# A change to a kernel

A Trainium2 kernel in raw Bass. Each change is traced through the code before it is run; then its result is given, and at the end why.

## The inputs

From the reference program:

~~~python
kernel_name = 'mk_seq_postln_d1_jaxref_r8_54e6e2'
_drawn_inputs = setup_inputs
def setup_inputs(seed: int=0):
    np.random.seed(seed)
    _w = jnp.asarray
    def _L0_attn_setup():
        import jax, jax.numpy as jnp
        import numpy as np
        DT_MIN, DT_MAX = (0.001, 0.1)
        CHUNK = 64
        key = jax.random.key(seed)
        ks = jax.random.split(key, 8)
        b, L, D = (2, 512, 128)
        d_inner, d_state, nheads, K = (256, 128, 32, 4)
        conv_dim = d_inner + 2 * d_state
        d_in_proj = 2 * d_inner + 2 * d_state + nheads
        f32 = jnp.float32
        return {'x': jax.random.normal(ks[0], (b, L, D), f32), 'in_proj_w': jax.random.normal(ks[1], (d_in_proj, D), f32) * D ** (-0.5), 'conv_w': jax.random.normal(ks[2], (conv_dim, K), f32) * 0.3, 'conv_b': jnp.zeros((conv_dim,), f32), 'dt_bias': jax.random.normal(ks[3], (nheads,), f32) * 0.5, 'A_log': jnp.log(jax.random.uniform(ks[4], (nheads,), f32, 1.0, 16.0)), 'D_skip': jnp.ones((nheads,), f32), 'norm_w': jnp.ones((d_inner,), f32), 'out_proj_w': jax.random.normal(ks[5], (D, d_inner), f32) * d_inner ** (-0.5), 'ln_w': jnp.ones((D,), f32), 'ln_b': jnp.zeros((D,), f32)}
    _L0_attn_in = _L0_attn_setup()
    def _L0_ffn_setup():
        import jax, jax.numpy as jnp
        import numpy as np
        B, S, H, I, E, K = (4, 256, 128, 344, 4, 2)
        key = jax.random.key(seed)
        ks = jax.random.split(key, 8)
        inv_h = 1.0 / np.sqrt(H)
        inv_i = 1.0 / np.sqrt(I)
        return {'x': jax.random.normal(ks[0], (B, S, H), jnp.float32), 'gate_w': jax.random.normal(ks[1], (E, H), jnp.float32) * inv_h, 'eg': jax.random.normal(ks[2], (E, I, H), jnp.float32) * inv_h, 'eu': jax.random.normal(ks[3], (E, I, H), jnp.float32) * inv_h, 'ed': jax.random.normal(ks[4], (E, H, I), jnp.float32) * inv_i, 'sg': jax.random.normal(ks[5], (I, H), jnp.float32) * inv_h, 'su': jax.random.normal(ks[6], (I, H), jnp.float32) * inv_h, 'sd': jax.random.normal(ks[7], (H, I), jnp.float32) * inv_i}
    _L0_ffn_in = _L0_ffn_setup()
    _d = {'L0_attn_x': _L0_attn_in['x'], 'L0_attn_in_proj_w': _L0_attn_in['in_proj_w'], 'L0_attn_conv_w': _L0_attn_in['conv_w'], 'L0_attn_conv_b': _L0_attn_in['conv_b'], 'L0_attn_dt_bias': _L0_attn_in['dt_bias'], 'L0_attn_A_log': _L0_attn_in['A_log'], 'L0_attn_D_skip': _L0_attn_in['D_skip'], 'L0_attn_norm_w': _L0_attn_in['norm_w'], 'L0_attn_out_proj_w': _L0_attn_in['out_proj_w'], 'L0_attn_ln_w': _L0_attn_in['ln_w'], 'L0_attn_ln_b': _L0_attn_in['ln_b'], 'L0_ffn_gate_w': _L0_ffn_in['gate_w'], 'L0_ffn_eg': _L0_ffn_in['eg'], 'L0_ffn_eu': _L0_ffn_in['eu'], 'L0_ffn_ed': _L0_ffn_in['ed'], 'L0_ffn_sg': _L0_ffn_in['sg'], 'L0_ffn_su': _L0_ffn_in['su'], 'L0_ffn_sd': _L0_ffn_in['sd']}
    _x0 = _d['L0_attn_x']
    _d['L0_attn_x'] = jax.random.normal(jax.random.fold_in(jax.random.key(seed), 1), (8, 256, 128), dtype=_x0.dtype)
    del _x0
    return _d
def setup_inputs(seed=0):
    import zlib
    import numpy as np
    out = dict(_drawn_inputs(seed))
    spreads = {'L0_attn_conv_b': (0.0, 0.1),
     'L0_attn_D_skip': (1.0, 0.2),
     'L0_attn_norm_w': (1.0, 0.2),
     'L0_attn_ln_w': (1.0, 0.2),
     'L0_attn_ln_b': (0.0, 0.1)}
    factors = {}
    for name, (base, spread) in spreads.items():
        noise = np.random.default_rng([zlib.crc32(name.encode()), seed]).standard_normal(out[name].shape)
        drawn = base * np.exp(spread * noise) if base else spread * noise
        out[name] = jnp.asarray(drawn.astype(out[name].dtype))
    for name, factor in factors.items():
        out[name] = (out[name] * factor).astype(out[name].dtype)
    return out
~~~

## The kernel

This version passes the check below. Parts that the changes do not touch are left out, as marked.

~~~python
from contextlib import ExitStack
import numpy as np
import concourse.bass as bass
from concourse import mybir
F32 = mybir.dt.float32
F32R = mybir.dt.float32r
ALU = mybir.AluOpType
ACT = mybir.ActivationFunctionType
P = 128
NB, L, D = 8, 256, 128
NT = L // P
Q = 64
NC = L // Q
NH, HD = 32, 8
DI = NH * HD
NP = NH // 2
K = 4
DT_MIN, DT_MAX = 0.001, 0.1
EPS = 1e-5
E, I = 4, 344
NE = E + 1
HC = [(0, 128), (128, 128), (256, 88)]
BT = 512
NBLK = NB * L // BT
NR = 64 + 4 * NC
PADW = 96 * NH // 4
class Batch:
    def __init__(self, k, par, half):
        self.k, self.par, self.half = k, par, half
        self.first = isinstance(k, int) and k == 0
        self.early = isinstance(k, int) and k < 2
def mamba_moe(nc, a, out):
    with ExitStack() as ctx:
        def sb(name, shape, dt=F32):
            return ctx.enter_context(nc.sbuf_tensor(name, shape, dt))
        def sem(name):
            return ctx.enter_context(nc.semaphore(name))
        def view(t, part, nparts, off, dims):
            row = 1
            for n in t.shape[1:]:
                row *= n
            return bass.AP(t, part * row + off, [[row, nparts], *dims])
        sums_d = [nc.dram_tensor(f"sums_d{p}", [64, NC, Q], F32, kind="Internal").ap() for p in range(2)]
        bank = [ctx.enter_context(nc.psum_tensor(f"bank{i}", [P, 512], F32)) for i in range(8)]
# ... lines 45 to 83 left out
        wd = sb("wd", [P, NE, len(HC), D])
# ... lines 85 to 118 left out
        yv = sb("yv", [P, 2, L])
# ... lines 120 to 144 left out
        lg = sb("lg", [P, NB * NT, E])
# ... lines 146 to 155 left out
        s_sua = sem("setup_scalar")
        s_sup = sem("setup_pool")
# ... lines 158 to 210 left out
        s_kp = sem("x1_kept")
        s_x1p = sem("x1t_in_psum")
        s_x1f = sem("x1t_copied")
        s_x1l = sem("x1t_low")
        s_lp = sem("logits_in_psum")
        s_lg = sem("logits_kept")
        s_gp = sem("gate_in_psum")
        s_uo = sem("up_in_psum")
        s_si = sem("gate_silu")
        s_h = sem("hidden_ready")
        s_dn = sem("hidden_used")
        s_ye = sem("expert_in_psum")
        s_cb = sem("comb_steps")
        s_ac = sem("acc_steps")
        s_f2 = sem("final_stats")
        s_fp = sem("final_rsqrt")
        s_fo = sem("final_ready")
        s_out = sem("stored")
        sg, hh = cw_b, th
# ... lines 230 to 234 left out
        NTT = NB * NT
        cmx = sb("cmx", [P, NTT])
        cex = sb("cex", [P, NTT, E])
        csm = sb("csm", [P, NTT])
        crc = sb("crc", [P, NTT])
        cpr = sb("cpr", [P, NTT, E])
        cge = sb("cge", [P, 6, NTT])
        crk = sb("crk", [P, NTT, E])
        csl = sb("csl", [P, NTT, E])
        cts = sb("cts", [P, NTT])
        comb = sb("comb", [P, NTT, E])
        block = ctx.enter_context(nc.Block())
        N_W = 9
        N_PS = 3
        @block.sync
        def _(sp):
            def load_x(b):
                at, once = (x if isinstance(x, int) else sp.snap(x) for x in (b.k * (D * L), b.k - 1))
                if not b.early:
                    sp.wait_ge(s_xh, once)
                    sp.wait_ge(s_xl, once)
                    sp.wait_ge(s_x2x, once)
                sp.dma_start(xTf[:, b.par, :], bass.AP(a["xT"].tensor, at, [[L, D], [1, L]])).then_inc(s_xin[b.par], 16)
                sp.dma_start(xtok[:, b.par, :, :], bass.AP(a["x"].tensor, at, [[D, P], [P * D, NT], [1, D]])).then_inc(s_xin[b.par], 16)
# ... lines 259 to 290 left out
            for c, (h0, hn) in enumerate(HC):
                sp.dma_start(wd[0:hn, 0:E, c, :], a["edT"][:, h0:h0 + hn, :].rearrange("e i d -> i e d")).then_inc(s_w2, 16)
                sp.dma_start(wd[0:hn, E, c, :], a["sdT"][h0:h0 + hn, :]).then_inc(s_out if c == len(HC) - 1 else s_w2, 16)
            flatten(Batch(1, 1, 0))
            sp.wait_ge(s_sua, 6)
            sp.wait_ge(s_sup, 1)
            sp.dma_start(gu_f[:, 0:E * I], a["euT"]).then_inc(s_up, 16)
            sp.dma_start(gu_f[:, E * I:], a["suT"]).then_inc(s_up, 16)
            def body(b, nxt, nxt2, prv):
                if nxt2:
                    load_x(nxt2)
                if nxt and not nxt.early:
                    flatten(nxt)
            body(Batch(0, 0, 0), Batch(1, 1, 0), Batch(2, 0, 1), None)
            with sp.Fori(0, 2) as i:
                body(Batch(2 * i + 1, 1, i), Batch(2 * i + 2, 0, i + 1), Batch(2 * i + 3, 1, i + 1), Batch(2 * i, 0, i))
                body(Batch(2 * i + 2, 0, i + 1), Batch(2 * i + 3, 1, i + 1), Batch(2 * i + 4, 0, i + 2), Batch(2 * i + 1, 1, i))
            body(Batch(5, 1, 2), Batch(6, 0, 3), Batch(7, 1, 3), Batch(4, 0, 2))
            body(Batch(6, 0, 3), Batch(7, 1, 3), None, Batch(5, 1, 2))
            with sp.Fori(0, NBLK) as n:
                sp.wait_ge(s_fo, 4 * n + 4)
                sp.dma_start(out[bass.ds(n * BT, BT), :].rearrange("(t p) d -> p t d", p=P), fo[:, :, :]).then_inc(s_out, 16)
            sp.wait_ge(s_out, 16 * (NBLK + 1))
        def schedule(pieces, eng):
            def body(b, nxt, prv):
                pieces(b, nxt, prv)
            b = [Batch(k, k % 2, k // 2) for k in range(NB)]
            body(None, b[0], None)
            body(b[0], b[1], None)
            with eng.Fori(0, NB // 2 - 1) as i:
                k0, k1, k2, k3 = (Batch(2 * i + n, n % 2, i + n // 2) for n in range(4))
                body(k1, k2, k0)
                body(k2, k3, k1)
            body(b[7], None, b[6])
            body(None, None, b[7])
        @block.tensor
        def _(pe):
            def mm3(dst, hi, lo, rhi, rlo, first, last):
                pe.matmul(dst, hi, rhi, start=first, stop=False)
                pe.matmul(dst, hi, rlo, start=False, stop=False)
                return pe.matmul(dst, lo, rhi, start=False, stop=last)
            def dt_proj(b):
                pe.wait_ge(s_xh, b.k + 1)
                pe.wait_ge(s_xl, b.k + 1)
                if b.first:
                    pe.wait_ge(s_su, 2)
                    pe.wait_ge(s_sua, 2)
                else:
                    pe.wait_ge(s_pad, 4 * b.k)
                    pe.wait_ge(s_xd, 2 * b.k)
                h, l = xTh[b.par][:, K - 1:], xTl[b.par][:, K - 1:]
                mm3(ps_a[0:64, 0:L], w_hi[:, 256:320], w_lo[:, 256:320], h, l, True, True).then_inc(s_dtp, 1)
            def conv(b, dst, chunks):
                for m, ch in enumerate(chunks):
                    o = dst[:, m * L:(m + 1) * L]
                    for t in range(K):
                        c = slice(ch * P, ch * P + P)
                        mm3(o, cv_hi[:, t, c], cv_lo[:, t, c], xTh[b.par][:, t:t + L], xTl[b.par][:, t:t + L], t == 0, False)
                    ins = pe.matmul(o, cb_r[:, ch * P:ch * P + P], ones_r[:, :], start=False, stop=True)
                ins.then_inc(s_xp, 1)
            def x_proj(b):
                if b.first:
                    pe.wait_ge(s_su, 8)
                    pe.wait_ge(s_sua, 4)
                    pe.wait_ge(s_ps, N_PS)
                else:
                    pe.wait_ge(s_pad, 4 * b.k - 2)
                    pe.wait_ge(s_xd, 2 * b.k - 1)
                conv(b, ps_b, (0, 1))
            def bc_proj(b):
                if b.first:
                    pe.wait_ge(s_su, 9)
                    pe.wait_ge(s_sua, 5)
                pe.wait_ge(s_td, b.k + 1)
                conv(b, ps_a, (2, 3))
            def z_proj(b):
                pe.wait_ge(s_sl, 3 * b.k + 1)
                h, l = xTh[b.par][:, K - 1:], xTl[b.par][:, K - 1:]
                for m in range(2):
                    c = slice(m * P, m * P + P)
                    ins = mm3(ps_b[:, m * L:(m + 1) * L], w_hi[:, c], w_lo[:, c], h, l, True, True)
                ins.then_inc(s_xp, 1)
            def turn_dt(b):
                pe.wait_ge(s_sl, 3 * b.k + 2)
# ... lines 375 to 379 left out
                for c in range(1, NC):
                    pe.transpose(ps_a[:, c * 64:c * 64 + 64], dd2[:, c, :, :].rearrange("h a q -> h (a q)"), ident[0:64, 0:64])
                pe.matmul(ps_a[:, 256:320], ones32[:, :], ddiag[:, :, :], start=True, stop=True).then_inc(s_ddp, 1)
            def turn_b(b):
                pe.wait_ge(s_sl, 3 * b.k + 3)
                pe.matmul(ps_b[0:Q, 0:P], bc[b.par][:, 0, 0:Q], ident[:, :], start=True, stop=True)
                for c in range(1, 3):
                    ins = pe.transpose(ps_b[0:Q, c * P:c * P + P], bc[b.par][:, 0, c * Q:c * Q + Q], ident[:, :])
                ins.then_inc(s_btp, 1)
# ... lines 389 to 397 left out
            def turn_x(b):
                pe.wait_ge(s_bt, b.k + 1)
                pe.wait_ge(s_x2, 2 * (b.k + 1))
                for c in range(NC):
                    dst = ps_b if c < 2 else ps_a
                    if c == 2:
                        pe.wait_ge(s_eb, b.k + 1)
                    for m in range(2):
                        ins = pe.transpose(dst[:, (c % 2) * DI + m * P:(c % 2) * DI + (m + 1) * P],
                                           xs2[:, m, c, :, :].rearrange("h a q -> h (a q)"), ident[:, :])
                    if c % 2:
                        ins.then_inc(s_xtp, 1)
            def g_of(b):
                pe.wait_ge(s_b2, b.k + 1)
                for c in range(NC):
                    ins = pe.matmul(ps_gl[:, c * Q:c * Q + Q], b2[:, c, :, :].rearrange("h a q -> h (a q)"),
                                    bc[b.par][:, 1, c * Q:c * Q + Q], start=True, stop=True)
                ins.then_inc(s_g, 1)
# ... lines 416 to 446 left out
            def y_out(b):
                for c in range(1, NC):
                    pe.wait_ge(s_s, 3 * b.k + c)
                    for m in range(2):
                        ins = pe.matmul(ps_yo[:, m * L + c * Q:m * L + c * Q + Q], st[:, c - 1, m * P:(m + 1) * P],
                                        bc[b.par][:, 1, c * Q:c * Q + Q], start=True, stop=True)
                ins.then_inc(s_yo, 1)
            def project(b):
                pe.wait_ge(s_sq, b.k + 1)
                pe.wait_ge(s_y, 5 * (b.k + 1))
                pe.wait_ge(s_s, 3 * (b.k + 1))
                for t in range(NT):
                    for m in range(2):
                        pe.matmul(ps_so[:, t * D:(t + 1) * D], yf[:, m, t * P:(t + 1) * P], wo[:, m, :], start=(m == 0), stop=(m == 1))
                for t in range(NT):
                    for m in range(2):
                        ins = pe.matmul(ps_so[:, 256 + t:257 + t], ysq[:, m, t * P:(t + 1) * P], ones[:, 0:1], start=(m == 0), stop=(m == 1))
                ins.then_inc(s_op, 1)
            def turn_x1(b):
                pe.wait_ge(s_x1, 2 * (b.k + 1))
                if b.k is not None and not (isinstance(b.k, int) and b.k == 7):
                    pe.wait_ge(s_gm, b.k + 2)
                for t in range(NT):
                    ins = pe.transpose(ps_gl[:, t * P:(t + 1) * P], x1c[:, b.par, t, :], ident[:, :])
                ins.then_inc(s_x1p, 1)
            def logits(b):
                pe.wait_ge(s_x1f, 2 * (b.k + 1))
                for t in range(NT):
                    ins = pe.matmul(ps_gl[:, 256 + t * E:256 + (t + 1) * E], x1Tf[:, t * P:(t + 1) * P], gw[:, :], start=True, stop=True)
                ins.then_inc(s_lp, 1)
            def pieces(b, nxt, prv):
                if b:
                    g_of(b)
                    seg(b, 0)
                    seg(b, 1)
                if prv:
                    project(prv)
                if nxt:
                    dt_proj(nxt)
                    x_proj(nxt)
                if b:
                    y_in(b, 0)
                    seg(b, 2)
                    y_in(b, 1)
                    seg(b, 3)
                if nxt:
                    bc_proj(nxt)
                if b:
                    y_in(b, 2)
                    seg(b, 4)
                    state(b, 0)
                    y_in(b, 3)
                    seg(b, 5)
                if nxt:
                    z_proj(nxt)
                if prv:
                    turn_x1(prv)
                if b:
                    state(b, 1)
                    y_in(b, 4)
                    seg(b, 6)
                    y_in(b, 5)
                    seg(b, 7)
                    state(b, 2)
                if prv:
                    logits(prv)
                if nxt:
                    turn_dt(nxt)
                    turn_b(nxt)
                if b:
                    y_in(b, 6)
                    y_in(b, 7)
                    y_out(b)
                if nxt:
                    spread_exp(nxt)
                    turn_x(nxt)
            pe.wait_ge(s_su, 1)
            schedule(pieces, pe)
            pe.wait_ge(s_sua, 7)
            pe.wait_ge(s_lg, NB)
            pe.wait_ge(s_sup, 2)
            pe.wait_ge(s_x1l, NB)
            steps = [(e, c) for e in ([E] + list(range(E))) for c in range(len(HC))]
            NS = len(steps)
            def up(n, s):
                e, c = steps[s]
                h0, hn = HC[c]
                w = slice(e * I + h0, e * I + h0 + hn)
                xh, xl = x1h[:, bass.ds(n * BT, BT)], x1l[:, bass.ds(n * BT, BT)]
                g, u = bank[s % 3], bank[3 + s % 3]
                if s >= 3:
                    pe.wait_ge(s_h, n * NS + s - 2)
                mm3(g[0:hn, :], g_hi[:, w], g_lo[:, w], xh, xl, True, True).then_inc(s_gp, 1)
                mm3(u[0:hn, :], u_hi[:, w], u_lo[:, w], xh, xl, True, True).then_inc(s_uo, 1)
            def down(n, s):
                e, c = steps[s]
                hn = HC[c][1]
                o = s // len(HC)
                pe.wait_ge(s_h, n * NS + s + 1)
                if c == 0:
                    pe.wait_ge(s_ac, n * 17 + 1 + (1 + 4 * (o - 2) if o >= 2 else 0))
                for t in range(4):
                    ins = pe.matmul(bank[6 + o % 2][:, t * D:(t + 1) * D], hh[0:hn, s % 3, t * P:(t + 1) * P], wd[0:hn, e, c, :],
                                    start=(c == 0 and t == 0), stop=(c == len(HC) - 1), skip_group_check=True)
                ins.then_inc(s_dn, 1)
            with pe.Fori(0, NBLK) as n:
                for s in range(NS + 2):
                    if s < NS:
                        up(n, s)
                    if s >= 2:
                        down(n, s - 2)
        @block.scalar
        def _(act):
            for r in range(2):
                act.dma_start(alog[32 * r:32 * r + 32, :], a["alog"]).then_inc(s_ws, 16)
                act.dma_start(dtb[32 * r:32 * r + 32, :], a["dtb"]).then_inc(s_ws, 16)
                act.dma_start(cw_b[:, :, 256 * r:256 * r + 256], a["cwT"][:, 256 * r:256 * r + 256].rearrange("(o k) c -> o k c", o=1).broadcast_to([P, K, 256])).then_inc(s_wc, 16)
# ... lines 564 to 566 left out
            act.wait_ge(s_ws, 16 * 7)
            act.activation(aexp[:, :], alog[:, :], ACT.Exp).then_inc(s_sua, 1)
            act.wait_ge(s_su, 1)
            act.activation(w_hi[:, :], w_cv[:, :], ACT.Copy).then_inc(s_sua, 1)
            act.activation(cb_s[:, :], cb_f, ACT.Copy, scale=0.5).then_inc(s_sua, 1)
            def setup_conv():
                for m in range(2):
                    act.wait_ge(s_su, 4 + m)
                    act.activation(cv_hi[:, :, m * 256:m * 256 + 256], cw_b[:, :, m * 256:m * 256 + 256], ACT.Copy).then_inc(s_sua, 1)
            def setup_rows():
                act.wait_ge(s_w, 16 * N_W)
                for p in range(2):
                    act.activation(neg[p][64:NR, :, :, :].rearrange("r c h q -> r (c h q)"), ones4_f[64:NR, :, :].rearrange("r c n -> r (c n)"),
                                   ACT.Copy).then_inc(s_sr, 1)
                    act.activation(mov[p][0:64, :], sel_f, ACT.Copy).then_inc(s_sr, 1)
                act.activation(selE[:, :], selE_f, ACT.Copy).then_inc(s_sr, 1)
            def x_high(b):
                act.wait_ge(s_xin[b.par], 32 * (b.half + 1))
                if not b.early:
                    act.wait_ge(s_xp, 3 * (b.k - 1))
                act.activation(xTh[b.par][:, K - 1:], xTf[:, b.par, :], ACT.Copy).then_inc(s_xh, 1)
            def dt_tanh(b):
                act.wait_ge(s_dtp, b.k + 1)
                if b.first:
                    act.wait_ge(s_su, 3)
                else:
                    act.wait_ge(s_dt, 3 * b.k - 2)
                act.activation(tdt[:, :], ps_a[0:64, 0:L], ACT.Tanh, bias=dtb_h[:, 0:1], scale=0.5).then_inc(s_td, 1)
            def silu_tanh(b, n, src):
                act.wait_ge(s_xp, 3 * b.k + n + 1)
                if not b.first:
                    act.wait_ge(s_sl, 3 * (b.k - 1) + n + 1)
                act.activation(th[:, n, :], src[:, :], ACT.Tanh).then_inc(s_th, 1)
# ... lines 600 to 639 left out
            def decays(b, n):
                act.wait_ge(s_sg, 8 * b.k + n + 1)
                if not (b.first and n < 2):
                    act.wait_ge(s_m, 8 * b.k + n - 1)
                act.activation(ee[:, n % 2, :], ps_seg[n % 2][:, :], ACT.Exp).then_inc(s_e, 1)
            def y_square(b):
                act.wait_ge(s_y, 5 * (b.k + 1))
                if not b.first:
                    act.wait_ge(s_op, b.k)
                act.activation(ysq[:, :, :], yf[:, :, :], ACT.Square).then_inc(s_sq, 1)
            def x1_turned(b):
                act.wait_ge(s_x1p, b.k + 1)
                act.activation(x1Tf[:, :], ps_gl[:, 0:L], ACT.Copy).then_inc(s_x1f, 1)
                act.activation(x1h[:, bass.ds(b.k * L, L)], ps_gl[:, 0:L], ACT.Copy).then_inc(s_x1f, 1)
            def keep_logits(b):
                act.wait_ge(s_lp, b.k + 1)
                act.activation(lg[:, bass.ds(b.k * NT, NT), :], ps_gl[:, 256:256 + NT * E], ACT.Copy).then_inc(s_lg, 1)
            def pieces(b, nxt, prv):
                if nxt:
                    x_high(nxt)
                    if nxt.first:
                        setup_conv()
                if b:
                    decays(b, 0)
                    decays(b, 1)
                if nxt:
                    dt_tanh(nxt)
                    if nxt.first:
                        setup_rows()
                if b:
                    decays(b, 2)
                if nxt:
                    silu_tanh(nxt, 0, ps_b)
                if b:
                    decays(b, 3)
                if nxt:
                    exps(nxt)
                    silu_tanh(nxt, 1, ps_a)
                    double(nxt, "x")
                if b:
                    decays(b, 4)
                    decays(b, 5)
                if nxt:
                    silu_tanh(nxt, 2, ps_b)
                    double(nxt, "b")
                    double(nxt, "dt")
                if prv:
                    x1_turned(prv)
                if b:
                    decays(b, 6)
                    decays(b, 7)
                if prv:
                    keep_logits(prv)
                if nxt:
                    copies(nxt)
                if b:
                    y_square(b)
            def once():
                act.wait_ge(s_gu, 32)
                act.activation(g_hi[:, :], gu_f[:, :], ACT.Copy).then_inc(s_sua, 1)
            b = [Batch(k, k % 2, k // 2) for k in range(NB)]
            pieces(None, b[0], None)
            once()
            pieces(b[0], b[1], None)
            act.wait_ge(s_up, 32)
            act.activation(u_hi[:, :], gu_f[:, :], ACT.Copy).then_inc(s_sua, 1)
            with act.Fori(0, NB // 2 - 1) as i:
                k0, k1, k2, k3 = (Batch(2 * i + n, n % 2, i + n // 2) for n in range(4))
                pieces(k1, k2, k0)
                pieces(k2, k3, k1)
            pieces(b[7], None, b[6])
            pieces(None, None, b[7])
            act.wait_ge(s_cb, 2)
            act.activation(cex[:, :, :], cpr[:, :, :], ACT.Exp).then_inc(s_sua, 1)
            NS = NE * len(HC)
            with act.Fori(0, NBLK) as n:
                for s in range(NS):
                    hn = HC[s % 3][1]
                    act.wait_ge(s_gp, n * NS + s + 1)
                    if s >= 3:
                        act.wait_ge(s_h, n * NS + s - 2)
                    act.activation(sg[0:hn, s % 3, :], bank[s % 3][0:hn, :], ACT.Silu).then_inc(s_si, 1)
        @block.vector
        def _(dve):
            dve.wait_ge(s_wi, 16 * 3)
            dve.tensor_scalar(w_cv[:, 256:320], w_raw[:, 768:832], 1.0, None, ALU.mult)
            dve.tensor_scalar(w_cv[:, 0:256], w_raw[:, 0:256], 0.5, None, ALU.mult).then_inc(s_su, 1)
            dve.wait_ge(s_sua, 2)
            dve.tensor_tensor(w_lo[:, :], w_cv[:, :], w_hi[:, :].bitcast(F32), ALU.subtract).then_inc(s_su, 1)
            dve.wait_ge(s_ws, 16 * 7)
            dve.tensor_scalar(dtb_h[:, :], dtb[:, :], 0.5, None, ALU.mult)
            dve.tensor_scalar(aneg[:, :], aexp[:, :], -1.0, None, ALU.mult).then_inc(s_su, 1)
            dve.wait_ge(s_wc, 16 * 3)
            for m in range(2):
                dve.scalar_tensor_tensor(out=cw_b[:, :, m * 256:m * 256 + 256], in0=cw_b[:, :, m * 256:m * 256 + 256], scalar=0.5,
                                         in1=view(x1, 0, P, 256 + m * 256, [[0, K], [1, 256]]), op0=ALU.mult, op1=ALU.mult).then_inc(s_su, 1)
            dve.tensor_scalar(cb_h, cb_f, hilo[:, 1:2], 0.5, ALU.mult, ALU.mult).then_inc(s_su, 1)
            dve.wait_ge(s_sua, 4)
            dve.tensor_tensor(cv_lo[:, :, 0:256], cw_b[:, :, 0:256], cv_hi[:, :, 0:256].bitcast(F32), ALU.subtract).then_inc(s_su, 1)
            dve.wait_ge(s_su, 6)
            dve.scalar_tensor_tensor(out=cb_r[:, :], in0=cb_s[:, :].bitcast(F32), scalar=hilo[:, 0:1], in1=cb_h, op0=ALU.mult, op1=ALU.add).then_inc(s_su, 1)
            dve.wait_ge(s_sua, 5)
            dve.tensor_tensor(cv_lo[:, :, 256:512], cw_b[:, :, 256:512], cv_hi[:, :, 256:512].bitcast(F32), ALU.subtract).then_inc(s_su, 1)
            def dt_chain(b):
                dve.wait_ge(s_td, b.k + 1)
                if not b.first:
                    dve.wait_ge(s_ddp, b.k)
                dve.tensor_scalar(dd[:, :], tdt[:, :], (DT_MAX - DT_MIN) / 2, (DT_MAX + DT_MIN) / 2, ALU.mult, ALU.add).then_inc(s_dt, 1)
                dve.wait_ge(s_dt, 3 * b.k + 1)
                dve.tensor_scalar(dA[:, :], dd[:, :], aneg[:, 0:1], None, ALU.mult).then_inc(s_dt, 1)
# ... lines 750 to 754 left out
                if b.first:
                    dve.wait_ge(s_w, 16 * N_W)
                dve.tensor_tensor_scan(acum[:, :], reset[:, :], dA[:, :], 0.0, ALU.mult, ALU.add).then_inc(s_dt, 1)
            def silu(b, n, src, dst):
                dve.wait_ge(s_th, 3 * b.k + n + 1)
# ... lines 760 to 766 left out
                dve.scalar_tensor_tensor(out=dst[b.par][:, :, :].rearrange("p a l -> p (a l)"), in0=th[:, n, :], scalar=1.0,
                                         in1=src[:, :], op0=ALU.add, op1=ALU.mult).then_inc(s_sl, 1)
            def pad_x(b, g):
                src = ps_b if g == 0 else ps_a
                dve.wait_ge(s_xtp, 2 * b.k + g + 1)
                if g == 0:
                    dve.wait_ge(s_ddt, b.k + 1)
                    if b.first:
                        dve.wait_ge(s_pz, 1)
                    else:
                        dve.wait_ge(s_yd, 8 * b.k)
                        dve.wait_ge(s_st, 3 * b.k)
                for h2 in range(2):
                    dve.tensor_tensor(view(xpad, 64 * h2, 64, 2 * g * PADW + 8 * h2, [[PADW, 2], [48, NP], [1, HD]]),
                                      view(src, 64 * h2, 64, 8 * h2, [[DI, 2], [16, NP], [1, HD]]),
                                      view(ddt, 64 * h2, 64, 2 * g * 64 + h2, [[64, 2], [2, NP], [0, HD]]),
                                      ALU.mult).then_inc(s_pad, 1)
                n = 2 if g == 0 else 1
                dve.tensor_tensor(view(xdd, 0, 64, 2 * g * DI, [[DI, n], [HD, NH], [1, HD]]),
                                  view(src, 0, 64, 0, [[DI, n], [HD, NH], [1, HD]]),
                                  view(ddt, 0, 64, 2 * g * 64 + 32, [[64, n], [1, NH], [0, HD]]),
                                  ALU.mult).then_inc(s_xd, 1)
            def g_mask(b):
                dve.wait_ge(s_g, b.k + 1)
                if not b.first:
                    dve.wait_ge(s_m, 8 * b.k)
                dve.tensor_tensor(gm[:, :, :], view(ps_gl, 0, P, 0, [[Q, NC], [1, Q]]), view(tril, 0, P, 0, [[0, NC], [1, Q]]),
                                  ALU.mult).then_inc(s_gm, 1)
# ... lines 795 to 830 left out
            def norm_a(b):
                dve.wait_ge(s_op, b.k + 1)
                for t in range(NT):
                    dve.bn_stats(bn[:, t, :], ps_so[:, t * D:(t + 1) * D]).then_inc(s_ln, 1)
                dve.wait_ge(s_ln, 11 * b.k + 2)
                dve.tensor_scalar(m1[:, :], ps_so[:, 256:256 + NT], EPS / DI, EPS * EPS, ALU.mult, ALU.add).then_inc(s_ln, 1)
                for t in range(NT):
                    dve.bn_aggr(mv[:, t, :], bn[:, t, :]).then_inc(s_ln, 1)
                dve.wait_ge(s_ln, 11 * b.k + 5)
                dve.tensor_tensor(w1[:, :], mv[:, :, 1], m1[:, :], ALU.add).then_inc(s_ln, 1)
            def norm_b(b):
                dve.wait_ge(s_pw, 2 * b.k + 1)
                for t in range(NT):
                    dve.tensor_scalar(an[:, t, :], ps_so[:, t * D:(t + 1) * D], mv[:, t, 0:1], s1[:, t:t + 1], ALU.subtract, ALU.mult).then_inc(s_ln, 1)
                dve.wait_ge(s_ln, 11 * b.k + 8)
                dve.tensor_tensor(an[:, :, :], an[:, :, :], view(lnw, 0, P, 0, [[0, NT], [1, D]]), ALU.mult).then_inc(s_ln, 1)
                dve.wait_ge(s_ln, 11 * b.k + 9)
                dve.wait_ge(s_xx, b.k + 1)
                dve.tensor_tensor(rr[:, :, :], an[:, :, :], xx[:, b.par, :, :], ALU.add).then_inc(s_ln, 1)
            def norm_c(b):
                dve.wait_ge(s_ln, 11 * b.k + 10)
                for t in range(NT):
                    dve.bn_stats(bn2[:, t, :], rr[:, t, :]).then_inc(s_f2, 1)
                dve.wait_ge(s_f2, 5 * b.k + 2)
                dve.memset(pause[:, :], 0.0)
                for t in range(NT):
                    dve.bn_aggr(mv2[:, t, :], bn2[:, t, :]).then_inc(s_f2, 1)
                dve.wait_ge(s_f2, 5 * b.k + 4)
                dve.tensor_scalar(w2[:, :], mv2[:, :, 1], EPS, None, ALU.add).then_inc(s_f2, 1)
            def norm_d(b):
                dve.wait_ge(s_pw, 2 * b.k + 2)
                for t in range(NT):
                    dve.tensor_scalar(x1c[:, b.par, t, :], rr[:, t, :], mv2[:, t, 0:1], s2[:, t:t + 1], ALU.subtract, ALU.mult).then_inc(s_x1, 1)
                dve.memset(m1[:, 0:1], 0.0).then_inc(s_ln, 1)
            def pieces(b, nxt, prv):
                if b:
                    g_mask(b)
                    m_of(b, 0)
                if prv:
                    norm_a(prv)
                if b:
                    m_of(b, 1)
                if nxt:
                    dt_chain(nxt)
                if prv:
                    norm_b(prv)
                if b:
                    m_of(b, 2)
                if nxt:
                    silu(nxt, 0, ps_b, xs)
                if prv:
                    norm_c(prv)
                if b:
                    m_of(b, 3)
                    state(b, 0)
                if prv:
                    norm_d(prv)
                if nxt:
                    silu(nxt, 1, ps_a, bc)
                if b:
                    m_of(b, 4)
                    state(b, 1)
                    m_of(b, 5)
                if nxt:
                    silu(nxt, 2, ps_b, sz)
                if b:
                    m_of(b, 6)
                    state(b, 2)
                    m_of(b, 7)
                    y_of(b)
                if nxt:
                    pad_x(nxt, 0)
                    pad_x(nxt, 1)
            schedule(pieces, dve)
            dve.wait_ge(s_lg, NB)
            steps = 0
            def did(ins):
                nonlocal steps
                steps += 1
                ins.then_inc(s_cb, 1)
                dve.wait_ge(s_cb, steps)
            def over_e(t):
                return view(t, 0, P, 0, [[1, NTT], [0, E]])
            did(dve.tensor_reduce(cmx[:, :], lg[:, :, :], mybir.AxisListType.X, ALU.max))
            did(dve.tensor_tensor(cpr[:, :, :], lg[:, :, :], over_e(cmx), ALU.subtract))
            dve.wait_ge(s_sua, 8)
            did(dve.tensor_reduce(csm[:, :], cex[:, :, :], mybir.AxisListType.X, ALU.add))
            did(dve.reciprocal(crc[:, :], csm[:, :]))
            did(dve.tensor_tensor(cpr[:, :, :], cex[:, :, :], over_e(crc), ALU.mult))
            pairs = [(f, g) for f in range(E) for g in range(f + 1, E)]
            for n, (f, g) in enumerate(pairs):
                did(dve.tensor_tensor(cge[:, n, :], cpr[:, :, f], cpr[:, :, g], ALU.is_ge))
            for e in range(E):
                did(dve.memset(crk[:, :, e], float(E - 1 - e)))
                for n, (f, g) in enumerate(pairs):
                    if e in (f, g):
                        did(dve.tensor_tensor(crk[:, :, e], crk[:, :, e], cge[:, n, :], ALU.add if e == g else ALU.subtract))
            did(dve.scalar_tensor_tensor(out=csl[:, :, :], in0=crk[:, :, :], scalar=1.5, in1=cpr[:, :, :], op0=ALU.is_lt, op1=ALU.mult))
            did(dve.tensor_reduce(cts[:, :], csl[:, :, :], mybir.AxisListType.X, ALU.add))
            did(dve.tensor_scalar(csm[:, :], cts[:, :], 1e-20, None, ALU.add))
            did(dve.reciprocal(crc[:, :], csm[:, :]))
            dve.tensor_tensor(comb[:, :, :], csl[:, :, :], over_e(crc), ALU.mult).then_inc(s_ac, 1)
            NS = NE * len(HC)
            dve.wait_ge(s_kp, NB)
            def hidden(n, s):
                hn = HC[s % 3][1]
                dve.wait_ge(s_si, n * NS + s + 1)
                dve.wait_ge(s_uo, n * NS + s + 1)
                if s >= 3:
                    dve.wait_ge(s_dn, n * NS + s - 2)
                dve.tensor_tensor(hh[0:hn, s % 3, :], sg[0:hn, s % 3, :], bank[3 + s % 3][0:hn, :], ALU.mult).then_inc(s_h, 1)
            def add_expert(n, o):
                dve.wait_ge(s_dn, n * NS + 3 * o + 3)
                ps = bank[6 + o % 2]
                if o == 0:
                    dve.tensor_tensor(yv[:, :, :].rearrange("p a l -> p (a l)"), ps[:, :],
                                      x1[:, bass.ds(n * 4, 4), :].rearrange("p t d -> p (t d)"), ALU.add).then_inc(s_ac, 1)
                    return
                dve.wait_ge(s_ac, 17 * n + 2 + 4 * (o - 1))
                for t in range(4):
                    dve.scalar_tensor_tensor(out=acc[:, t, :], in0=ps[:, t * D:(t + 1) * D], scalar=comb[:, bass.ds(n * 4 + t, 1), o - 1],
                                             in1=acc[:, t, :], op0=ALU.mult, op1=ALU.add).then_inc(s_ac, 1)
            with dve.Fori(0, NBLK) as n:
                for s in range(NS):
                    hidden(n, s)
                    if s >= 5 and s % 3 == 2:
                        add_expert(n, s // 3 - 1)
                add_expert(n, NE - 1)
                dve.wait_ge(s_ac, 17 * n + 18)
                for t in range(4):
                    dve.bn_stats(fbn[:, t, :], acc[:, t, :]).then_inc(s_f2, 1)
                dve.wait_ge(s_f2, 5 * NB + 9 * n + 4)
                dve.memset(pause[:, :], 0.0)
                for t in range(4):
                    dve.bn_aggr(fmv[:, t, :], fbn[:, t, :]).then_inc(s_f2, 1)
                dve.wait_ge(s_f2, 5 * NB + 9 * n + 8)
                dve.tensor_scalar(fw[:, :], fmv[:, :, 1], EPS, None, ALU.add).then_inc(s_f2, 1)
                dve.wait_ge(s_fp, n + 1)
                dve.wait_ge(s_out, 16 * (n + 1))
                for t in range(4):
                    dve.tensor_scalar(fo[:, t, :], acc[:, t, :], fmv[:, t, 0:1], fs[:, t:t + 1], ALU.subtract, ALU.mult).then_inc(s_fo, 1)
        @block.gpsimd
        def _(pool):
            steps = 0
            def step(ins):
                nonlocal steps
                steps += 1
                ins.then_inc(s_ps, 1)
                pool.wait_ge(s_ps, steps)
            for p in range(2):
                pool.memset(xTh[p][:, 0:K - 1].bitcast(F32), 0.0)
# ... lines 982 to 988 left out
            def x_low(b):
                pool.wait_ge(s_xh, b.k + 1)
                if not b.early:
                    pool.wait_ge(s_xp, 3 * (b.k - 1))
                pool.tensor_tensor(xTl[b.par][:, K - 1:], xTf[:, b.par, :], xTh[b.par][:, K - 1:].bitcast(F32), ALU.subtract).then_inc(s_xl, 1)
            def sums(b):
                pool.wait_ge(s_dt, 3 * (b.k + 1))
                if not b.first:
                    pool.wait_ge(s_fw, 16 * b.k)
                pool.tensor_tensor(view(adif, 0, 64, 0, [[Q, NC], [1, Q]]), view(acum, 0, 64, Q - 1, [[Q, NC], [0, Q]]),
                                   view(acum, 0, 64, 0, [[Q, NC], [1, Q]]), ALU.subtract).then_inc(s_df, 1)
                pool.tensor_copy(a_hl[:, :], acum[:, :]).then_inc(s_ah, 1)
                pool.wait_ge(s_ah, b.k + 1)
                pool.wait_ge(s_df, b.k + 1)
                pool.tensor_tensor(a_hl[32:64, :], acum[32:64, :], a_hl[32:64, :].bitcast(F32), ALU.subtract).then_inc(s_al, 1)
                pool.wait_ge(s_al, b.k + 1)
                if b.first:
# ... lines 1006 to 1008 left out
                pool.tensor_tensor(neg[b.par][0:64, :, :, :], view(a_hl, 0, 64, 0, [[Q, NC], [0, 2], [1, Q]]).bitcast(F32),
                                   view(negpar, 0, 64, 0, [[0, NC], [1, 2], [0, Q]]), ALU.mult).then_inc(s_ng, 1)
            def exp_parts(b):
                pool.wait_ge(s_et, b.k + 1)
# ... lines 1013 to 1021 left out
                pool.tensor_tensor(dd[32:64, :], dd[32:64, :], adif[32:64, :], ALU.mult).then_inc(s_dd, 1)
                pool.tensor_tensor(e_hl[32:64, :], eT[32:64, :], e_hl[32:64, :].bitcast(F32), ALU.subtract).then_inc(s_el, 1)
                pool.wait_ge(s_el, b.k + 1)
                pool.wait_ge(s_dd, b.k + 1)
# ... lines 1026 to 1034 left out
            def power_a(b):
                pool.wait_ge(s_ln, 11 * b.k + 6)
                pool.tensor_tensor(s1[:, :], w1[:, :], mhalf[:, 0:NT], ALU.pow).then_inc(s_pw, 1)
            def power_b(b):
                pool.wait_ge(s_f2, 5 * (b.k + 1))
                pool.tensor_tensor(s2[:, :], w2[:, :], mhalf[:, 0:NT], ALU.pow).then_inc(s_pw, 1)
            def keep_x1(b):
                pool.wait_ge(s_x1, 2 * (b.k + 1))
                pool.tensor_copy(x1[:, bass.ds(b.k * NT, NT), :], x1c[:, b.par, :, :]).then_inc(s_kp, 1)
            def x1_low(b):
                pool.wait_ge(s_x1f, 2 * (b.k + 1))
                pool.tensor_tensor(x1l[:, bass.ds(b.k * L, L)], x1Tf[:, :], x1h[:, bass.ds(b.k * L, L)].bitcast(F32), ALU.subtract).then_inc(s_x1l, 1)
            def once():
                pool.wait_ge(s_w2, 16 * 8)
                for m in range(2):
                    pool.tensor_scalar(wo[:, m, :], wo_f[:, m, :], nw[:, m:m + 1], None, ALU.mult)
                pool.wait_ge(s_sua, 6)
                pool.tensor_tensor(g_lo[:, :], gu_f[:, :], g_hi[:, :].bitcast(F32), ALU.subtract).then_inc(s_sup, 1)
            def pieces(b, nxt, prv):
                if nxt:
                    x_low(nxt)
                if prv:
                    power_a(prv)
                if nxt:
                    sums(nxt)
                    if b and b.first:
                        once()
                if prv:
                    power_b(prv)
                if nxt:
                    exp_parts(nxt)
                    double_x(nxt)
                if prv:
                    keep_x1(prv)
                    x1_low(prv)
# ... lines 1070 to 1083 left out
def constants():
# ... lines 1085 to 1092 left out
    return {
# ... lines 1094 to 1096 left out
        "c_reset": np.tile((np.arange(L) % Q != 0).astype(np.float32), (64, 1)),
# ... lines 1098 to 1102 left out
def kernel(**inputs):
# ... lines 1104 to 1118 left out
    for name, x in arrays.items():
        data[f"in_{name}"] = np.ascontiguousarray(x)
        aps[name] = nc.dram_tensor(f"in_{name}", x.shape, _mybir.dt.from_np(x.dtype), kind="ExternalInput").ap()
    out = nc.dram_tensor("out_0", (NB * L, D), _mybir.dt.float32, kind="ExternalOutput").ap()
# ... lines 1123 to 1126 left out
~~~

## The check

Each version is built for the chip and then run in the instruction-level simulator with its race detector on. The run must end, and the outputs must be finite and agree with the reference within bounds. A version can fail by a data race, a semaphore race, a deadlock, NaN or inf, wrong values, a read of memory that it has not written, or a refusal by the build. The simulator fills memory that was never written with NaN and refuses most reads of bytes that still belong to an earlier tile. The race detector takes semaphore waits and drains, with what follows from them, as order. Queue order serves between TensorE's matmuls and transposes, except in the row-tile case below; on another engine it does not order a compute instruction's write after an earlier compute instruction's read, whatever the distance. It also counts as data races, when nothing orders them, two engines on one PSUM bank and 32-partition quadrant, reads included; two matmuls from different row tiles of one tiling mode into one bank and quadrant; and two Pool instructions in which different Q7 cores both read or both write the same 16 partitions, the cores being counted from each operand's start partition. A wait on an engine's compute instruction covers its earlier compute instructions. Most reads of SBUF or PSUM bytes last written under another tensor's name are refused, padding included.

## Change 1, to the kernel above

~~~diff
--- before.py
+++ after.py
@@ -238,7 +238,7 @@
         csm = sb("csm", [P, NTT])
         crc = sb("crc", [P, NTT])
         cpr = sb("cpr", [P, NTT, E])
-        cge = sb("cge", [P, 6, NTT])
+        cge = sb("cge", [P, NTT, E, E])
         crk = sb("crk", [P, NTT, E])
         csl = sb("csl", [P, NTT, E])
         cts = sb("cts", [P, NTT])
@@ -308,7 +308,7 @@
             body(Batch(5, 1, 2), Batch(6, 0, 3), Batch(7, 1, 3), Batch(4, 0, 2))
             body(Batch(6, 0, 3), Batch(7, 1, 3), None, Batch(5, 1, 2))
             with sp.Fori(0, NBLK) as n:
-                sp.wait_ge(s_fo, 4 * n + 4)
+                sp.wait_ge(s_fo, 4 * n + 5)
                 sp.dma_start(out[bass.ds(n * BT, BT), :].rearrange("(t p) d -> p t d", p=P), fo[:, :, :]).then_inc(s_out, 16)
             sp.wait_ge(s_out, 16 * (NBLK + 1))
         def schedule(pieces, eng):
@@ -322,7 +322,9 @@
                 body(k1, k2, k0)
                 body(k2, k3, k1)
             body(b[7], None, b[6])
-            body(None, None, b[7])
+        b7 = Batch(NB - 1, (NB - 1) % 2, (NB - 1) // 2)
+        NS = NE * len(HC)
+        ps_g, ps_u, ps_e = bank[0:3], (bank[3], bank[6], bank[7]), (bank[5], bank[4])
         @block.tensor
         def _(pe):
             def mm3(dst, hi, lo, rhi, rlo, first, last):
@@ -522,19 +524,14 @@
                     turn_x(nxt)
             pe.wait_ge(s_su, 1)
             schedule(pieces, pe)
-            pe.wait_ge(s_sua, 7)
-            pe.wait_ge(s_lg, NB)
-            pe.wait_ge(s_sup, 2)
-            pe.wait_ge(s_x1l, NB)
             steps = [(e, c) for e in ([E] + list(range(E))) for c in range(len(HC))]
-            NS = len(steps)
             def up(n, s):
                 e, c = steps[s]
                 h0, hn = HC[c]
                 w = slice(e * I + h0, e * I + h0 + hn)
                 xh, xl = x1h[:, bass.ds(n * BT, BT)], x1l[:, bass.ds(n * BT, BT)]
-                g, u = bank[s % 3], bank[3 + s % 3]
-                if s >= 3:
+                g, u = ps_g[s % 3], ps_u[s % 3]
+                if s >= 3 or not isinstance(n, int):
                     pe.wait_ge(s_h, n * NS + s - 2)
                 mm3(g[0:hn, :], g_hi[:, w], g_lo[:, w], xh, xl, True, True).then_inc(s_gp, 1)
                 mm3(u[0:hn, :], u_hi[:, w], u_lo[:, w], xh, xl, True, True).then_inc(s_uo, 1)
@@ -545,16 +542,32 @@
                 pe.wait_ge(s_h, n * NS + s + 1)
                 if c == 0:
                     pe.wait_ge(s_ac, n * 17 + 1 + (1 + 4 * (o - 2) if o >= 2 else 0))
+                    if o == 1:
+                        pe.wait_ge(s_lg, NB)
                 for t in range(4):
-                    ins = pe.matmul(bank[6 + o % 2][:, t * D:(t + 1) * D], hh[0:hn, s % 3, t * P:(t + 1) * P], wd[0:hn, e, c, :],
+                    ins = pe.matmul(ps_e[o % 2][:, t * D:(t + 1) * D], hh[0:hn, s % 3, t * P:(t + 1) * P], wd[0:hn, e, c, :],
                                     start=(c == 0 and t == 0), stop=(c == len(HC) - 1), skip_group_check=True)
                 ins.then_inc(s_dn, 1)
-            with pe.Fori(0, NBLK) as n:
-                for s in range(NS + 2):
-                    if s < NS:
-                        up(n, s)
-                    if s >= 2:
-                        down(n, s - 2)
+            def ffn(n, more):
+                for s in range(NS):
+                    down(n, s)
+                    if s + 3 < NS:
+                        up(n, s + 3)
+                    elif more:
+                        if s + 3 == NS:
+                            pe.wait_ge(s_x1l, NB)
+                        up(n + 1, s + 3 - NS)
+            project(b7)
+            pe.wait_ge(s_sua, 7)
+            pe.wait_ge(s_sup, 2)
+            pe.wait_ge(s_x1l, 2)
+            for s in range(3):
+                up(0, s)
+            turn_x1(b7)
+            logits(b7)
+            with pe.Fori(0, NBLK - 1) as n:
+                ffn(n, True)
+            ffn(NBLK - 1, False)
         @block.scalar
         def _(act):
             for r in range(2):
@@ -708,17 +721,25 @@
                 pieces(k1, k2, k0)
                 pieces(k2, k3, k1)
             pieces(b[7], None, b[6])
-            pieces(None, None, b[7])
+            def silu_gate(n, s):
+                hn = HC[s % 3][1]
+                act.wait_ge(s_gp, n * NS + s + 1)
+                if s >= 3 or not isinstance(n, int):
+                    act.wait_ge(s_h, n * NS + s - 2)
+                act.activation(sg[0:hn, s % 3, :], ps_g[s % 3][0:hn, :], ACT.Silu).then_inc(s_si, 1)
+            def ffn(n, more):
+                for s in range(3, NS + 3 if more else NS):
+                    silu_gate(n + s // NS, s % NS)
+            silu_gate(0, 0)
+            silu_gate(0, 1)
+            x1_turned(b7)
+            silu_gate(0, 2)
+            keep_logits(b7)
             act.wait_ge(s_cb, 2)
             act.activation(cex[:, :, :], cpr[:, :, :], ACT.Exp).then_inc(s_sua, 1)
-            NS = NE * len(HC)
-            with act.Fori(0, NBLK) as n:
-                for s in range(NS):
-                    hn = HC[s % 3][1]
-                    act.wait_ge(s_gp, n * NS + s + 1)
-                    if s >= 3:
-                        act.wait_ge(s_h, n * NS + s - 2)
-                    act.activation(sg[0:hn, s % 3, :], bank[s % 3][0:hn, :], ACT.Silu).then_inc(s_si, 1)
+            with act.Fori(0, NBLK - 1) as n:
+                ffn(n, True)
+            ffn(NBLK - 1, False)
         @block.vector
         def _(dve):
             dve.wait_ge(s_wi, 16 * 3)
@@ -902,47 +923,45 @@
                     pad_x(nxt, 0)
                     pad_x(nxt, 1)
             schedule(pieces, dve)
-            dve.wait_ge(s_lg, NB)
-            steps = 0
-            def did(ins):
-                nonlocal steps
-                steps += 1
-                ins.then_inc(s_cb, 1)
-                dve.wait_ge(s_cb, steps)
-            def over_e(t):
-                return view(t, 0, P, 0, [[1, NTT], [0, E]])
-            did(dve.tensor_reduce(cmx[:, :], lg[:, :, :], mybir.AxisListType.X, ALU.max))
-            did(dve.tensor_tensor(cpr[:, :, :], lg[:, :, :], over_e(cmx), ALU.subtract))
-            dve.wait_ge(s_sua, 8)
-            did(dve.tensor_reduce(csm[:, :], cex[:, :, :], mybir.AxisListType.X, ALU.add))
-            did(dve.reciprocal(crc[:, :], csm[:, :]))
-            did(dve.tensor_tensor(cpr[:, :, :], cex[:, :, :], over_e(crc), ALU.mult))
-            pairs = [(f, g) for f in range(E) for g in range(f + 1, E)]
-            for n, (f, g) in enumerate(pairs):
-                did(dve.tensor_tensor(cge[:, n, :], cpr[:, :, f], cpr[:, :, g], ALU.is_ge))
-            for e in range(E):
-                did(dve.memset(crk[:, :, e], float(E - 1 - e)))
-                for n, (f, g) in enumerate(pairs):
-                    if e in (f, g):
-                        did(dve.tensor_tensor(crk[:, :, e], crk[:, :, e], cge[:, n, :], ALU.add if e == g else ALU.subtract))
-            did(dve.scalar_tensor_tensor(out=csl[:, :, :], in0=crk[:, :, :], scalar=1.5, in1=cpr[:, :, :], op0=ALU.is_lt, op1=ALU.mult))
-            did(dve.tensor_reduce(cts[:, :], csl[:, :, :], mybir.AxisListType.X, ALU.add))
-            did(dve.tensor_scalar(csm[:, :], cts[:, :], 1e-20, None, ALU.add))
-            did(dve.reciprocal(crc[:, :], csm[:, :]))
-            dve.tensor_tensor(comb[:, :, :], csl[:, :, :], over_e(crc), ALU.mult).then_inc(s_ac, 1)
-            NS = NE * len(HC)
-            dve.wait_ge(s_kp, NB)
             def hidden(n, s):
                 hn = HC[s % 3][1]
                 dve.wait_ge(s_si, n * NS + s + 1)
                 dve.wait_ge(s_uo, n * NS + s + 1)
-                if s >= 3:
+                if s >= 3 or not isinstance(n, int):
                     dve.wait_ge(s_dn, n * NS + s - 2)
-                dve.tensor_tensor(hh[0:hn, s % 3, :], sg[0:hn, s % 3, :], bank[3 + s % 3][0:hn, :], ALU.mult).then_inc(s_h, 1)
+                dve.tensor_tensor(hh[0:hn, s % 3, :], sg[0:hn, s % 3, :], ps_u[s % 3][0:hn, :], ALU.mult).then_inc(s_h, 1)
+            def gate():
+                steps = 0
+                def did(ins):
+                    nonlocal steps
+                    steps += 1
+                    ins.then_inc(s_cb, 1)
+                    dve.wait_ge(s_cb, steps)
+                def over_e(t):
+                    return view(t, 0, P, 0, [[1, NTT], [0, E]])
+                dve.wait_ge(s_lg, NB)
+                did(dve.tensor_reduce(cmx[:, :], lg[:, :, :], mybir.AxisListType.X, ALU.max))
+                did(dve.tensor_tensor(cpr[:, :, :], lg[:, :, :], over_e(cmx), ALU.subtract))
+                dve.wait_ge(s_sua, 8)
+                did(dve.tensor_reduce(csm[:, :], cex[:, :, :], mybir.AxisListType.X, ALU.add))
+                did(dve.reciprocal(crc[:, :], csm[:, :]))
+                did(dve.tensor_tensor(cpr[:, :, :], cex[:, :, :], over_e(crc), ALU.mult))
+                for e in range(E):
+                    for f0, f1, op in ((0, e, ALU.is_ge), (e, E, ALU.is_gt)):
+                        if f1 > f0:
+                            ins = dve.tensor_tensor(cge[:, :, e, f0:f1], cpr[:, :, f0:f1], view(cpr, 0, P, e, [[E, NTT], [0, f1 - f0]]), op)
+                did(ins)
+                did(dve.tensor_reduce(crk[:, :, :], cge[:, :, :, :], mybir.AxisListType.X, ALU.add))
+                did(dve.scalar_tensor_tensor(out=csl[:, :, :], in0=crk[:, :, :], scalar=1.5, in1=cpr[:, :, :], op0=ALU.is_lt, op1=ALU.mult))
+                did(dve.tensor_reduce(cts[:, :], csl[:, :, :], mybir.AxisListType.X, ALU.add))
+                did(dve.tensor_scalar(csm[:, :], cts[:, :], 1e-20, None, ALU.add))
+                did(dve.reciprocal(crc[:, :], csm[:, :]))
+                did(dve.tensor_tensor(comb[:, :, :], csl[:, :, :], over_e(crc), ALU.mult))
             def add_expert(n, o):
                 dve.wait_ge(s_dn, n * NS + 3 * o + 3)
-                ps = bank[6 + o % 2]
+                ps = ps_e[o % 2]
                 if o == 0:
+                    dve.wait_ge(s_fo, 4 * n + 1)
                     dve.tensor_tensor(yv[:, :, :].rearrange("p a l -> p (a l)"), ps[:, :],
                                       x1[:, bass.ds(n * 4, 4), :].rearrange("p t d -> p (t d)"), ALU.add).then_inc(s_ac, 1)
                     return
@@ -950,12 +969,7 @@
                 for t in range(4):
                     dve.scalar_tensor_tensor(out=acc[:, t, :], in0=ps[:, t * D:(t + 1) * D], scalar=comb[:, bass.ds(n * 4 + t, 1), o - 1],
                                              in1=acc[:, t, :], op0=ALU.mult, op1=ALU.add).then_inc(s_ac, 1)
-            with dve.Fori(0, NBLK) as n:
-                for s in range(NS):
-                    hidden(n, s)
-                    if s >= 5 and s % 3 == 2:
-                        add_expert(n, s // 3 - 1)
-                add_expert(n, NE - 1)
+            def final_norm(n):
                 dve.wait_ge(s_ac, 17 * n + 18)
                 for t in range(4):
                     dve.bn_stats(fbn[:, t, :], acc[:, t, :]).then_inc(s_f2, 1)
@@ -969,6 +983,29 @@
                 dve.wait_ge(s_out, 16 * (n + 1))
                 for t in range(4):
                     dve.tensor_scalar(fo[:, t, :], acc[:, t, :], fmv[:, t, 0:1], fs[:, t:t + 1], ALU.subtract, ALU.mult).then_inc(s_fo, 1)
+            def ffn(n, more):
+                for s in range(NS):
+                    if s % 3 == 2:
+                        add_expert(n, s // 3)
+                    if s + 3 < NS:
+                        hidden(n, s + 3)
+                    elif more:
+                        hidden(n + 1, s + 3 - NS)
+                final_norm(n)
+            norm_a(b7)
+            norm_b(b7)
+            norm_c(b7)
+            hidden(0, 0)
+            norm_d(b7)
+            dve.memset(cts[:, 0:1], 0.0).then_inc(s_ac, 1)
+            dve.memset(cts[:, 1:2], 0.0).then_inc(s_fo, 1)
+            hidden(0, 1)
+            hidden(0, 2)
+            gate()
+            dve.wait_ge(s_kp, NB)
+            with dve.Fori(0, NBLK - 1) as n:
+                ffn(n, True)
+            ffn(NBLK - 1, False)
         @block.gpsimd
         def _(pool):
             steps = 0
~~~

### Trace

1. Hunks in order.
 - `cge` goes from [P,6,16] to [P,16,4,4].
 - The sync engine's store wait becomes `s_fo >= 4n+5`.
 - `schedule` loses `body(None, None, b[7])`; `b7`, `NS`, `ps_g` (banks 0,1,2), `ps_u` (3,6,7) and `ps_e` (5,4) appear.
 - PE: the four waits before the FFN move, `s_x1l` first needing only 2; `down` gains an `s_lg` wait at o==1; the FFN becomes a pipeline three steps deep, with b7's tail woven in.
 - ACT: `silu_gate`, with b7's tail woven in.
 - DVE: `gate()` gets a new ranking; two memsets of `cts` increment `s_ac` and `s_fo`; `add_expert` o==0 waits on `s_fo`; `final_norm` is split out.

2. Does every engine still process batch 7's tail? PE has `project(b7)`, `turn_x1(b7)`, `logits(b7)`. ACT has `x1_turned(b7)`, `keep_logits(b7)`. DVE has norm_a to norm_d. Pool must issue power_a, power_b, keep_x1 and x1_low for b7, and its driver lies in lines 1070 to 1083, unprinted and unchanged. If that driver called `schedule`, the `s_pw` wait in `norm_b(b7)` would hang. Fourteen unseen lines fit a hand-written driver like ACT's (u_lo after `s_sua` 7, the loop, two closing calls, the final rsqrt loop); a call to `schedule` would need about six. The printed lines do not prove this, so it stays as a risk.

3. Startup cycle? PE after the schedule: `project(b7)` needs s_sq 8, s_y 40, s_s 24, all produced by the b7 pieces. Then s_sua 7 (exp, w_hi, cb_s, two conv, g_hi, u_hi), s_sup 2 and s_x1l 2. `up(0,0..2)` have no `s_h` wait, since n is an int and s<3. ACT `silu_gate(0,0)` needs s_gp 1, which is available. DVE runs norm_a, norm_b, norm_c, then `hidden(0,0)` on s_si 1 and s_uo 1, both available without norm_d. norm_d gives s_x1 16, turn_x1 runs, x1_turned follows silu_gate(0,1), and logits and keep_logits give s_lg 8. `gate` waits for s_lg 8 and s_sua 8; ACT does `cex` after s_cb 2. No cycle appears.

4. Early `up(0,·)` reads x1h and x1l columns 0..511, which are batches 0 and 1. x1_low waits `s_x1f >= 2*(b.k+1)`, after both ACT writes, so s_x1l 2 covers x1h as well. n=1 is first read by up(1,0), at s=12 in trip 0, after `s_x1l >= NB`.

5. PSUM during the overlap. up(0,·) fills banks 0,1,2,3,6,7 while ps_so (norm_a, norm_b) and ps_gl (turn_x1, logits) are live. The map of ps_so and ps_gl is left out. The guards treat them as 5 and 4: `down(0,0)` on bank 5 needs `s_ac >= 1`, signalled after norm_d, and `down(0,3)` on bank 4 needs `s_lg >= NB`. Could an older reader still use the other banks? `project(b7)` waits for s_y 40 and s_sq 8; y_square is ACT's last b7 piece and y_of comes after all m_of, so earlier DVE and ACT reads are covered. PE's own earlier writes have queue order.

6. `s_ac` count. The memset gives 1; each n adds 1+16=17. down o=0 and o=1: 17n+1, all of the previous trip. o=2: 17n+2, bank 5 read by o=0. o=3: 17n+6, bank 4 read by o=1. o=4: 17n+10, o=2 done. add_expert o=1 waits 17n+2, o=4 waits 17n+14, final_norm 17n+18. All are met exactly by earlier adds.

7. `s_fo` count. The memset gives 1, trip 0 reaches 5, trip 3 reaches 17. The store of n waits 4n+5: 5, 9, 13, 17. add_expert(n,0) waits 4n+1, so the previous trip's four fo instructions finished reading acc before yv is overwritten. `s_out`: 16 from the setup load lets fo of n=0 go; store 0 gives 32 for n=1; the final wait is 80.

8. Slots in the loop. `up(n,3)` waits s_h 15n+1, which follows hidden(n,0), the reader of bank 3; hidden itself followed the Silu of bank 0. Trip boundary: up(n+1,0) waits 15(n+1)-2 = 15n+13, hidden(n,12) done. hidden(n+1,0) waits s_dn 15n+13, down(n,12) done. In the Fori, n is not an int, so these waits are present; ACT's `n + 0` is likewise an expression. The last call has n=3 as an int but touches only s>=3. ACT runs s=3..17 in each of three trips after the static 0..2, then 3..14: 60 in all.

9. Loop deadlock? DVE at s=2 does add_expert(n,0) on s_dn 15n+3, before hidden(n,5). PE down(n,0..2) need only s_h 15n+3. down(n,6) needs s_ac 17n+2 from that add and s_h 15n+7 from s=3. At s=12, hidden(n+1,0) needs down(n,12), which needs add_expert(n,2) from s=8. At s=14, add_expert(n,4) needs down(n,14), whose h came at s=11. final_norm needs Pool's s_fp and the store; neither waits on PE. It flows.

10. Aliases `sg = cw_b` and `hh = th`. hidden(0,0) overwrites th. The last tanh and silu of b7 precede s_y 40, then project, up, s_gp, s_si: ordered. x1Tf is rewritten for b7 only after s_x1 16, hence after power_b(b7), which follows x1_low(b6) on Pool.

11. Ranking. For e, f<e uses is_ge and f>=e uses is_gt with self giving 0; all 16 entries per token are written. The sum equals (E-1-e) + adds − subtracts of the old form. `view(cpr,0,P,e,[[4,16],[0,k]])` matches the [16,k] output. At e=0 only is_gt runs; `did(ins)`, after both loops, waits on the last compare and so covers the earlier ones. The reduce over X gives [P,16,4]. `cge` grows 640 bytes per partition; the total cannot be formed.

12. The `cts` memsets are followed by `did` waits before the reduce overwrites cts. comb is complete by its own s_cb wait before add_expert o=1. x1 is read after s_kp 8.

13. `down(0,2)` reads `wd[0:88,E,2]`, loaded with its increment on `s_out`; no removed wait names s_out, and s_sua 7 and s_sup 2 are kept. What orders this load is not traced here. `s_x1l >= NB` and, by way of hidden, `s_kp` no longer precede this read, a small risk.

14. Weighing: the counts, slots and bank reuse close. The riskiest access is early up and down beside b7's ps_so and ps_gl, closed by `s_ac >= 1` and `s_lg >= NB` if the banks are as the guards imply. The unseen Pool driver is the main alternative, a hang. The forecast is a pass.

Verdict before the run: it passes the check (chance of passing: 82 in 100).

### Result

The version passed the check.

## Why change 1 passed

A near version failed with a data race:

~~~text
RaceCondition: Single-core race (core 0)
WRITE(yv) without proper synchronization with prior op READ(yv) which is DVE instruction #476, but this WRITE is only synchronized with DVE instructions through #475.
Prior Instruction I-3204 : DVE TensorScalarPtr wait:S[stored]>=R[DVE_tmp_3201] out=[dt.float32@yf_set:[[512, 128], [1, 128]]] in=[dt.float32@yv_set:[[512, 128], [1, 128]], dt.float32@fmv_set:[[8, 128], [1, 1]], dt.float32@fs_set:[[4, 128], [1, 1]]] op0=AluOpType.subtract reverse0=False op1=AluOpType.mult reverse1=False apply_transpose=False is_tensor_scalar_addr=False is_scalar_tensor_tensor=False is_tensor_tensor_scan=False negate_second_output=False  update:S[final_ready]++1
[cut]
~~~

From that version to this one:

~~~diff
--- before.py
+++ after.py
@@ -309,5 +309,5 @@
             body(Batch(6, 0, 3), Batch(7, 1, 3), None, Batch(5, 1, 2))
             with sp.Fori(0, NBLK) as n:
-                sp.wait_ge(s_fo, 4 * n + 4)
+                sp.wait_ge(s_fo, 4 * n + 5)
                 sp.dma_start(out[bass.ds(n * BT, BT), :].rearrange("(t p) d -> p t d", p=P), fo[:, :, :]).then_inc(s_out, 16)
             sp.wait_ge(s_out, 16 * (NBLK + 1))
@@ -962,4 +962,5 @@
                 ps = ps_e[o % 2]
                 if o == 0:
+                    dve.wait_ge(s_fo, 4 * n + 1)
                     dve.tensor_tensor(yv[:, :, :].rearrange("p a l -> p (a l)"), ps[:, :],
                                       x1[:, bass.ds(n * 4, 4), :].rearrange("p t d -> p (t d)"), ALU.add).then_inc(s_ac, 1)
@@ -998,4 +999,5 @@
             norm_d(b7)
             dve.memset(cts[:, 0:1], 0.0).then_inc(s_ac, 1)
+            dve.memset(cts[:, 1:2], 0.0).then_inc(s_fo, 1)
             hidden(0, 1)
             hidden(0, 2)
~~~

The easiest place to break is the reuse of the accumulator across blocks. `final_norm(n)` reads `acc`, whose bytes the message prints as `yv_set`, and `add_expert(n+1,0)` rewrites `yv`.

In the kernel before the change, `hidden(n+1,0)` was issued after the four `fo` instructions. The chain `s_h`, then `down`, then `s_dn` therefore covered them, by the check's rule that a wait on an engine's compute instruction covers its earlier compute instructions. The change issues `hidden(n+1,0)` to `hidden(n+1,2)` before `final_norm(n)`, so `s_dn >= 15(n+1)+3` no longer reaches those reads.

The near version lacks the `s_fo` wait. Its message names a READ(yv) by DVE #476, with order only through #475. The prior instruction carries the wait on `stored`, so it is likely the `t=0` output instruction, and #475 likely the `fw` instruction, covered through `s_fp`. Under the check, queue order does not put a DVE write after an earlier read.

`dve.wait_ge(s_fo, 4 * n + 1)` closes this. The extra memset makes the count 1 before block 0 and 4n+1 before block n. The store's `4 * n + 5` absorbs the same offset.

The trace in hindsight. The forecast was right. Step 7 decided it: it recounted `s_fo` as 1, 5 and finally 17, the store waits as 5, 9, 13, 17, and tied `4n+1` to the overwrite of `yv`. It did not say that moving `hidden(n+1,0..2)` ahead of `final_norm(n)` removed the older protection, and step 14 ranked the PSUM overlap as riskier. One detail of step 9 is wrong: `down(n,0..2)` do not need only `s_h`, since `down(n,0)` also waits for `s_ac >= 17n+1`. Step 6 counts that wait and the previous trip's adds meet it, so the conclusion stands. 

Step 13 left the `wd` load's ordering open; step 2 guessed at the Pool driver and step 5 inferred banks 5 and 4 from guards, and these two rest on left-out lines. The identity of `acc` and `yv` in step 7 does too, and the message confirms it. The pass settles these doubts for the simulator only; a chip was not run.

To carry over. When a pipelined loop issues the next block's work before the current block's last reads, check whether the wait that guarded the buffer's reuse still covers those reads, and recount every waiter on a semaphore that gains an initial increment.
